# A change to a kernel

A Trainium2 kernel in raw Bass. Each change is traced through the code before it is run; then its result is given, and at the end why.

## The inputs

The reference program's inputs, by name, type and shape:

~~~text
x: float32 [3125, 128]
src: int32 [53125]
dst: int32 [53125]
edge_attr_128: float32 [53125, 128]
edge_attr_64: float32 [53125, 64]
L0_gnn_w1: float32 [320, 128]
L0_gnn_b1: float32 [128]
L0_gnn_w2: float32 [128, 128]
L0_gnn_b2: float32 [128]
L0_gnn_wg: float32 [320, 128]
L0_gnn_bg: float32 [128]
L0_gnn_wu: float32 [256, 128]
L0_gnn_bu: float32 [128]
L1_gnn_W_neigh: float32 [128, 128]
L1_gnn_W_self: float32 [128, 128]
L1_gnn_b_self: float32 [128]
L2_gnn_W1: float32 [128, 128]
L2_gnn_a1s: float32 [128]
L2_gnn_a1d: float32 [128]
L2_gnn_We1: float32 [128, 128]
L2_gnn_ae1: float32 [128]
L2_gnn_b1: float32 [128]
L2_gnn_W2: float32 [128, 128]
L2_gnn_a2s: float32 [128]
L2_gnn_a2d: float32 [128]
L2_gnn_We2: float32 [128, 128]
L2_gnn_ae2: float32 [128]
L2_gnn_b2: float32 [128]
L3_gnn_W_l0: float32 [128, 128]
L3_gnn_b_l0: float32 [128]
L3_gnn_W_r0: float32 [128, 128]
L3_gnn_gamma0: float32 [128]
L3_gnn_beta0: float32 [128]
L3_gnn_W_l1: float32 [128, 128]
L3_gnn_b_l1: float32 [128]
L3_gnn_W_r1: float32 [128, 128]
L3_gnn_gamma1: float32 [128]
L3_gnn_beta1: float32 [128]
~~~

## The kernel

This version passes the check below. Parts that the changes do not touch are left out, as marked.

~~~python
from contextlib import ExitStack, contextmanager, nullcontext
import concourse.bass as bass
from concourse import mybir
ALU = mybir.AluOpType
ACT = mybir.ActivationFunctionType
AX = mybir.AxisListType.X
F32 = mybir.dt.float32
BF16 = mybir.dt.bfloat16
F8 = mybir.dt.float8e4
F16 = mybir.dt.float16
I32 = mybir.dt.int32
P = 128
J = 4
BE = P * J
W = P // 2
LB = 2
UN = 2 * LB
PAIRS = J // 2
WP, WA, WB, OFF = 20, 12, 16, 4
NSB, AT_DENSE = 8, 7
# ... lines 21 to 26 left out
def build_program(nc, a, out):
    N, D = a["x"].shape
    E = a["src"].shape[0]
    DE = a["edge_attr_64"].shape[1]
    assert D == P and DE == P // 2
    NB = -(-E // BE)
    assert NB % UN == 0 and NB <= P
    TAIL = E - (NB - 1) * BE
    TP, TR = TAIL // J, TAIL % J
    assert 0 < TAIL <= BE and TR > 0
    NT = -(-(N + W) // P)
    NODES = NT * P
    FT, FR = N // P, N % P
    ITERS = NB // UN
    STEPS = NB * PAIRS
    SB_BATCHES = NB // NSB
# ... lines 43 to 47 left out
    def sb(name, shape, dt=F32):
        return ctx.enter_context(nc.sbuf_tensor(name, shape, dt))
    def sem(name):
        return ctx.enter_context(nc.semaphore(name))
# ... lines 52 to 79 left out
    bank = [ctx.enter_context(nc.psum_tensor(f"bank{i}", [P, 512], F32)) for i in range(8)]
    ident = sb("ident", [P, P])
# ... lines 82 to 94 left out
    h_sb = sb("h_sb", [P, NT, P])
    y_sb = sb("y_sb", [P, NT, P])
    acc = sb("acc", [P, NODES])
    scratch = sb("scratch", [P, NODES])
# ... lines 99 to 106 left out
    def cut_blocks(sizes, widths, places):
        return [(sum(sizes[:k]), size, widths[k], places[k]) for k, size in enumerate(sizes)]
    SBP, ATP, LEAP, REST = PAIRS * SB_BATCHES, PAIRS * AT_DENSE, NSB - 1, 48
    M_BLOCKS = cut_blocks([SBP] * LEAP + [18, SBP - 18], [416] * LEAP + [292, 136], [0] * (LEAP + 1) + [292])
    A_BLOCKS = cut_blocks([ATP] * LEAP + [ATP // 2] * 2, [232] * LEAP + [120] * 2, [0] * (LEAP + 1) + [120])
    LAST = len(M_BLOCKS)
    M_COLS, A_COLS = [max(at + width for _, _, width, at in blocks) for blocks in (M_BLOCKS, A_BLOCKS)]
# ... lines 114 to 120 stand in the diff
    seg_last = sb("seg_last", [P, NT], I32)
    aux_n = sb("aux_n", [P, NT, 4])
# ... lines 123 to 129 left out
    CHUNK = [slice(t0, t1) for t0, t1 in zip([0] + DONE, DONE)]
    assert len(DONE) == LAST
    FAR = [NB * PAIRS, NSB * ATP, NB * J - 1, NB * PAIRS - 1, 2 * LAST, 2 * LAST, LAST - 1]
# ... lines 133 to 143 left out
    TABS = 3
    table_stored, table_in = [sem(f"table_stored{i}") for i in range(TABS)], [sem(f"table_in{i}") for i in range(2)]
    aux_rows = dram("aux_rows", [NB * BE, 4])
    tables = [dram(f"table{i}", [NODES, P]) for i in range(5)]
    LG = 4
# ... lines 149 to 164 left out
    def flat(t):
        return t.rearrange("p a b -> p (a b)")
    def prologue():
        with phase("pro") as (tmp, sem):
# ... lines 169 to 176 left out
            high = tmp("high", [P, 1])
# ... lines 178 to 190 left out
            at = {}
# ... lines 192 to 282 left out
                    counted("same", dve.tensor_tensor(same_f[:, 1:BE], dst_s[:, 1:BE], dst_s[:, 0:BE - 1], ALU.is_equal))
# ... lines 284 to 300 left out
                    counted("high", dve.tensor_scalar(high[:, :], part0[:, :], float(W), -float(W), ALU.is_ge, ALU.mult))
# ... lines 302 to 307 left out
                    counted("whole", dve.tensor_reduce(whole[:, :], same_f[:, :], AX, ALU.min))
# ... lines 309 to 368 left out
                    def keep(to, frm):
                        for rows in (slice(0, even), slice(even, NB)):
                            sp.dma_start(to(rows), frm(rows)).then_inc(stored, 16)
# ... lines 372 to 480 left out
    GROUP = 4
# ... lines 482 to 490 left out
    def reach(engine, s, n):
        if n > 0:
            engine.wait_ge(s, n)
# ... lines 494 to 541 left out
    def update(name, gate=False):
        with phase(name) as (sb, sem):
            sig = sb("sig", [P, NT, P]) if gate else None
            if gate:
                cnt = sb("cnt", [P, NT])
                turned, windows = sem("turned"), sem("windows")
            a_made, summed = sem("a_made"), sem("summed")
# ... lines 549 to 554 left out
                return CHUNKS[1][0] <= g and (g - CHUNKS[1][0]) % 2 == 1
            with nc.Block() as block:
                @block.sync
                def _(sp):
                    clear_spent(sp)
                    if not gate:
                        for k in range(TABS):
                            sp.wait_ge(table_stored[k], 16 * len(range(k, NSB, TABS)))
                @block.gpsimd
                def _(pool):
                    if gate:
                        for g in range(NG):
                            n = len(GROUPS[g])
# ... lines 568 to 572 left out
                def _(pe):
                    if gate:
                        turn_aux(pe, 1, turned)
                    for g in range(NG):
                        reach(pe, summed, tiles_to(g - ZB) if g >= ZB else 0)
# ... lines 578 to 581 left out
                def _(act):
# ... lines 583 to 591 left out
                    for g in range(NG):
                        if gate:
                            act.wait_ge(summed, tiles_to(g))
# ... lines 595 to 649 left out
        to = acc[:, bass.ds(start, W)]
# ... lines 651 to 654 left out
    def loaded_starts(engine, frm, most=N):
# ... lines 656 to 659 left out
    def self_parts(sem, x_from, w_self, w_neigh, b, spare, xT, flip=False, residual=False, w=None):
# ... lines 661 to 664 left out
        def load(sp):
            sp.dma_start(w[:, 0:P], w_self).then_inc(weights, 16)
            sp.dma_start(w[:, P:2 * P], w_neigh).then_inc(weights, 16)
            sp.dma_start(bias, spread(b)).then_inc(weights, 16)
# ... lines 669 to 684 left out
        def copy(act, g, r=0):
            act.wait_ge(turned, r * NG + g + 1)
            act.copy(xT[:, 0:len(GROUPS[g]) * P], spare[:, 0:len(GROUPS[g]) * P]).then_inc(copied, 1)
# ... lines 688 to 703 left out
        return load, turn_weights, place_weights, turn, copy, multiply, take, [turned, copied, made, taken, joined]
    def gated_pass(w_self, w_neigh, b):
        with phase("gated") as (sb, sem):
# ... lines 707 to 709 left out
            b2_rows = sb("b2_rows", [P, 2, P], BF16)
            ones_b = sb("ones_b", [P, P], BF16)
# ... lines 712 to 726 stand in the diff
            looks_made = sem("looks_made")
            loaded, ready = sem("loaded"), sem("ready")
            ea64_in, ea128_in = [[sem(f"{n}_in{u}") for u in range(UN // LB)] for n in ("ea64", "ea128")]
            relr_in = [sem(f"relr_in{u}") for u in range(UN // LB)]
            q_in = [sem(f"q_in{u}") for u in range(UN)]
            rows_in = [kept_sem(f"gated_rows_in{i}") for i in range(TICKS)]
# ... lines 733 to 739 stand in the diff
            load_self, _, _, turn_self, copy_self, multiply_self, take_self, self_sems = self_parts(
# ... lines 741 to 756 stand in the diff
                engine.sem_inc(ended, 1)
                engine.wait_ge(go, rr + 1)
            with nc.Block() as block:
                @block.sync
                def _(sp):
                    clear_spent(sp)
                    for half in (low, high):
                        sp.dma_start(we[half, 0:P], a["L0_gnn_w1"][2 * P:2 * P + DE, :]).then_inc(loaded, 16)
                        sp.dma_start(we[half, P:2 * P], a["L0_gnn_wg"][2 * P:2 * P + DE, :]).then_inc(loaded, 16)
# ... lines 766 to 768 left out
                    def load_edges(b):
                        u = b // LB % (UN // LB)
                        reach(sp, ea_turned, (b + LB - UN) * PAIRS)
                        for to, name, landed in ((ea64, "edge_attr_64", ea64_in[u]), (ea128, "edge_attr_128", ea128_in[u])):
# ... lines 773 to 775 left out
                            else:
                                e0, at = (NB - 1) * BE, (u + 1) * LB - 1
# ... lines 778 to 826 left out
                def _(pool):
                    with rounds_of(pool) as rr:
                        for q in range(NQ):
                            b, k, u = batch(q)
                            reach(pool, pre_ready, q - TICKS + 1)
# ... lines 832 to 836 left out
                        pool.wait_ge(pre_ready, NQ)
                        next_round(pool, rr)
# ... lines 839 to 845 stand in the diff
                    for l in range(2):
                        mm = pe.transpose(bank[7][:, l * P:(l + 1) * P], we_g[:, l, :], ident[:, :])
# ... lines 848 to 853 stand in the diff
                    def turn_ea(q):
                        b, k, u = batch(q)
                        if k == 0 and b % LB == 0:
# ... lines 857 to 865 stand in the diff
                        pe.wait_ge(eaT_ready, q + 1)
                        if k == 0:
                            pe.wait_ge(hotT_ready, b + 1)
                            pe.wait_ge(q_in[u], (b // UN + 1) * 32)
                        reach(pe, pre_ready, q - 1)
                        for c in range(2):
                            mm = pe.matmul(PRE[q % 2][:, c * 2 * P:(c + 1) * 2 * P], comb[:, u, k, c, :],
                                           wide_q[:, u, c, :], start=True, stop=True)
                        mm.then_inc(made, 1)
                    def turn_silu(q):
# ... lines 876 to 884 stand in the diff
                        reach(pe, msg_ready, q)
                        pe.matmul(M[:, 0:2 * P], ones_b[:, :], flat(b2_rows[:, :, :]), start=True, stop=False,
                                  skip_group_check=True)
                        for c in range(2):
                            mm = pe.matmul(M[:, c * P:(c + 1) * P], siluT[:, q % 2, c, :], w2[:, :], start=False,
                                           stop=True, skip_group_check=True)
                        mm.then_inc(m_made, 1)
                    def sum_up(q):
                        b, k, u = batch(q)
# ... lines 894 to 910 stand in the diff
                                multiply_self(pe, SELF_AT[i - 4])
                            if i < NQ:
                                turn_ea(i)
                            if 0 <= i - 2 < NQ:
                                make_pre(i - 2)
                            if 0 <= i - 4 < NQ:
# ... lines 917 to 924 stand in the diff
                        next_round(pe, rr)
                @block.scalar
                def _(act):
                    def place_eaT(q):
                        b, k, u = batch(q)
# ... lines 930 to 938 stand in the diff
                        act.activation(flat(sig[:, q % 4, :, :]), flat(pre[:, q % 2, :, :]), ACT.Sigmoid).then_inc(sig_ready, 1)
                    def copy_siluT(q):
# ... lines 941 to 963 stand in the diff
                                place_eaT(i)
                            if 0 <= i - 2 < NQ:
# ... lines 966 to 971 stand in the diff
                def _(dve):
                    start_windows(dve, windows)
# ... lines 974 to 981 stand in the diff
                                        .broadcast_to([W, UN, 2 * P])).then_inc(we_placed, 1)
                    link = chain(dve, split)
# ... lines 984 to 988 left out
                    for n in range(3):
                        for c in range(2):
                            dve.tensor_copy(b2_rows[32 * n:32 * n + 1, c, :], b2_part[32 * n:32 * n + 1, n, :]).then_inc(split, 1)
                    dve.wait_ge(windows, 3)
                    dve.wait_ge(ready, 2)
                    def place_hotT(b):
                        u = b % UN
                        if b % LB == 0:
                            dve.wait_ge(relr_in[u // LB], (b // UN + 1) * 32)
                        reach(dve, made, (b - UN + 1) * PAIRS)
                        for c, half in ((0, high), (1, low)):
                            ins = dve.tensor_scalar(comb[half, u, :, c, :], relr[half, u, :].rearrange("n (k p) -> n k p", p=P),
                                                    node[half, 0:1], None, ALU.is_equal)
                        ins.then_inc(hotT_ready, 1)
# ... lines 1003 to 1009 left out
                    def add_pre(q):
                        dve.wait_ge(made, q + 1)
                        dve.wait_ge(rows_in[q % TICKS], rr * (32 * (NQ // TICKS)) + 32 * (q // TICKS + 1))
                        reach(dve, sig_ready, q - 1)
                        reach(dve, silu_ready, q - 1)
                        dve.tensor_tensor(flat(pre[:, q % 2, :, :]), PRE[q % 2][:, :], flat(rows[:, q % TICKS, :, :]),
                                          ALU.add).then_inc(pre_ready, 1)
                    def make_silu(q):
                        dve.wait_ge(sig_ready, q + 1)
                        reach(dve, s_turned, q - 1)
                        dve.tensor_tensor(silu[:, q % 2, :, :], pre[:, q % 2, :, 0:P], sig[:, q % 4, :, 0:P],
                                          ALU.mult).then_inc(silu_ready, 1)
                    def make_hot(b):
                        reach(dve, summed, (b - UN + 1) * PAIRS)
                        dve.tensor_tensor(hot[:, b % UN, :, :], over_chunks(iota), rel[:, b, :]
                                          .rearrange("p (j n) -> p j n", n=1).broadcast_to([P, J, W]), ALU.is_equal).then_inc(hot_ready, 1)
# ... lines 1026 to 1042 stand in the diff
                                place_hotT(i // PAIRS)
                            if 0 <= i - 2 < NQ:
                                add_pre(i - 2)
                            if 0 <= i - 3 < NQ:
                                make_silu(i - 3)
                            if 0 <= i - 4 < NQ and (i - 4) % PAIRS == 0:
# ... lines 1049 to 1056 stand in the diff
                            if i < NQ and i % (LG * PAIRS) == LG * PAIRS - 2:
                                make_looks(i // (LG * PAIRS))
                        dve.wait_ge(added, NB)
# ... lines 1060 to 1062 left out
    def edge_pass(name, sb, sem, table, rows_at, hot_at, finished, weights=None):
        body = UN
        ITERS = NB // body
        GT = body * PAIRS
        HR = 4
        assert NB % body == 0 and body % LB == 0 and body % HR == 0
        idx = sb("r_idx", [P, body, J], I32)
        rows = rows_at.rearrange("p (n c d) -> p n c d", n=GT, c=2)
        hot = hot_at.rearrange("p (h j n) -> p h j n", h=HR, j=J)
        idx_in = [sem(f"r_idx_in{u}") for u in range(body // LB)]
        rows_in = [kept_sem(f"{name}_r_rows_in{i}") for i in range(GT)]
        windows, ready, plain = sem("r_windows"), sem("r_ready"), sem("r_plain")
        hot_ready, added, summed, used = sem("r_hot_ready"), sem("r_added"), sem("r_summed"), sem("r_rows_used")
        SEG = [bank[0], bank[1]]
# ... lines 1077 to 1081 left out
        def only_when(engine):
            R = engine.value_load(rounds[0:1, 0:1], min_val=1, max_val=MAX_ROUNDS)
# ... lines 1084 to 1106 left out
        def by_pe(pe, R):
            def sum_gathered(rr, it, i):
                done(pe, added, batch_of(rr, it, i) - 1)
                done(pe, hot_ready, batch_of(rr, it, i) + 1)
                for k in range(PAIRS):
                    pe.wait_ge(rows_in[i * PAIRS + k], (rr * ITERS + it + 1) * 32)
                    for c in range(2):
                        j, at = 2 * k + c, i * PAIRS + k
                        mm = pe.matmul(SEG[i % 2][:, 0:W], rows[:, at, c, :], hot[:, i % HR, j, :], start=(j == 0),
                                       stop=(j == J - 1), skip_group_check=True)
                    mm.then_inc(used, 1)
                done(pe, used, pair_of(rr, it, i, PAIRS))
                pe.sem_inc(summed, 1)
            steps_of(pe, summed, used)
            with pe.Fori(0, R) as rr:
                with pe.Fori(0, ITERS) as it:
                    for i in range(body):
                        sum_gathered(rr, it, i)
# ... lines 1125 to 1173 left out
    def attention_pass(l, table, rows, rows_in):
        with phase(f"attention{l}") as (sb, sem):
            HB, LR, WR, CR, TB = 4, 4, 3, 4, 3
            hot = scratch[:, 0:HB * J * W].rearrange("p (h j n) -> p h j n", h=HB, j=J)
# ... lines 1178 to 1187 left out
            v, t, nothing, hot_made = sem("v"), sem("t"), sem("nothing"), sem("hot_made")
            aux_in = kept_sem(f"attention{l}_aux_in")
            hot_ready, summed, added, applied = sem("hot_ready"), sem("summed"), sem("added"), sem("applied")
# ... lines 1191 to 1224 left out
            with nc.Block() as block:
# ... lines 1226 to 1284 left out
                def _(pe):
# ... lines 1286 to 1302 left out
                    def apply(k, tiles):
                        first, size, width, at = A_BLOCKS[k]
# ... lines 1305 to 1429 left out
    def thirds(x_from, xs, left, sems):
        cast0, cast1, rest0, rest1 = sems
        def cast(act, g, k):
            if k == 0:
                act.copy(xs[:, cut(g), 0, :], x_from[:, cut(g), :]).then_inc(cast0, 1)
            else:
                act.wait_ge(rest0, g + 1)
                act.copy(xs[:, cut(g), 1, :], left[:, cut(g), :]).then_inc(cast1, 1)
# ... lines 1438 to 1447 left out
    def mean_build(name, table, x_from, w_self, w_neigh, b):
# ... lines 1449 to 1465 stand in the diff
            cast, rest = thirds(x_from, xs, left, (cast0, cast1, rest0, rest1))
            NDD = NB * PAIRS
            SELF = {5 + 6 * g: g for g in range(NG)}
            SPLIT_AT = {2 + 3 * k // 2: PARTS_ORDER[k] for k in range(len(PARTS_ORDER))}
# ... lines 1470 to 1491 stand in the diff
                        store_rows(sp, table, x_from, tabled)
# ... lines 1493 to 1500 left out
                def _(act):
                    def clear(k):
                        first, _, width, at = M_BLOCKS[k]
                        s = home(first)
                        reach(act, applied, s - TABS + 1)
                        if s >= TABS:
                            act.wait_ge(table_stored[s % TABS], 16 * (s // TABS))
                        rest_from, rest_to = at + width - REST, M_COLS if k < LEAP else at + width
                        act.copy(counts[:, s % TABS, :, rest_from:rest_to],
                                 zero[:, 0:1].rearrange("p (a b) -> p a b", a=1).broadcast_to([P, NT, rest_to - rest_from])).then_inc(cleared, 1)
                    def copy_counts(n, values):
                        act.wait_ge(counted, n + 1)
                        if opens(M_BLOCKS, n):
                            act.wait_ge(cleared, sum(block[0] <= n for block in M_BLOCKS))
                        reach(act, copied, n)
                        act.copy(counts[:, home(n) % TABS, :, bass.ds(values[n % SBP], WP)],
                                 BANKS_C[n % CR][:, 0:NT * WP].rearrange("p (t w) -> p t w", w=WP)).then_inc(copied, 1)
                    act.wait_ge(nothing, 1)
# ... lines 1519 to 1533 left out
                def _(pe):
                    def count(n):
# ... lines 1536 to 1544 left out
                        pe.matmul(to[:, :, OFF:WP], lo[:, n % LR, 1, :], wide_b[:, n % WR, :], start=False, stop=True,
                                  skip_group_check=True).then_inc(counted, 1)
                    def apply(k, parts):
                        first, size, width, at = M_BLOCKS[k]
# ... lines 1549 to 1576 left out
                def _(dve):
                    link = chain(dve, v)
                    def make_lo(n):
                        b, k = n // PAIRS, n % PAIRS
                        reach(dve, counted, n - LR + 2)
                        dve.tensor_tensor(lo[:, n % LR, :, :], lo_iota[:, :].rearrange("p (a n) -> p a n", a=1).broadcast_to([P, 2, P]),
                                          src_lo[:, b, 2 * k:2 * k + 2].rearrange("p (j n) -> p j n", n=1).broadcast_to([P, 2, P]),
                                          ALU.is_equal).then_inc(lo_ready, 1)
                    def make_wide(n):
                        b, k = n // PAIRS, n % PAIRS
                        reach(dve, counted, n - WR + 1)
                        dve.tensor_scalar(wide_a[:, n % WR, :], code_iota[:, 0:NT * WA], code[:, b, 2 * k:2 * k + 1], None, ALU.is_equal)
                        dve.tensor_scalar(wide_b[:, n % WR, :], code_iota[:, :], code[:, b, 2 * k + 1:2 * k + 2], None, ALU.is_equal).then_inc(wide_ready, 1)
                    def make_onto(b):
                        reach(dve, counted, PAIRS * (b - XR) + PAIRS + 1)
# ... lines 1592 to 1597 stand in the diff
                        to = acc[:, bass.ds(start, width)]
                        dve.wait_ge(applied, k + 1)
                        if k == 0:
                            dve.wait_ge(acc_clear, 1)
                        reach(dve, added, k)
                        dve.tensor_tensor(to, to, BANKS_D[k % 2][:, 0:width], ALU.add).then_inc(added, 1)
# ... lines 1604 to 1609 left out
                    dve.memset(zero[:, :], 0.0).then_inc(nothing, 1)
# ... lines 1611 to 1616 left out
                    for k, w, size, n in block_steps(M_BLOCKS):
                        if n is not None and n + AHEAD < NDD:
                            make_lo(n + AHEAD)
# ... lines 1620 to 1625 stand in the diff
                            dve.wait_ge(rest1, SELF[n - 3] + 1)
                            take_self(dve, SELF[n - 3])
                        if n == FLAG_AT:
                            look_for_general()
# ... lines 1630 to 1635 stand in the diff
                        fall_dve(dve, R)
    def norm_chunks(name, sb, sem, x):
# ... lines 1638 to 1664 left out
    def mean_passes():
        with phase("mean3") as (sb, sem):
# ... lines 1667 to 1675 left out
            added, applied, a_made, summed = sem("added"), sem("applied"), sem("a_made"), sem("summed")
# ... lines 1677 to 1700 left out
            with nc.Block() as block:
# ... lines 1702 to 1741 left out
                def _(act):
# ... lines 1743 to 1748 left out
                    def split(c):
# ... lines 1750 to 1769 left out
                def _(pe):
                    def apply(l, k, parts):
                        _, _, width, at = M_BLOCKS[k]
# ... lines 1773 to 1901 left out
    def attend(l, x_from, table, rows, rows_in, a_s, a_d):
# ... lines 1903 to 1905 left out
        NGR, CH, HR, LB_ = NLG, LC, 9, 4
        with phase(f"attend{l}") as (sb, sem):
# ... lines 1908 to 1911 left out
            if l == 1:
                upto, every, spare_at = sb("upto", [P, P]), sb("every", [P, P]), sb("spare_at", [P, NT])
                inner, outer, start, last_f = [sb(n, [P, NT]) for n in ("inner", "outer", "start", "last_f")]
                seg_parts, ends_made, ends_taken, numbered, seg_ready = [sem(n) for n in ("seg_parts", "ends_made", "ends_taken", "numbered", "seg_ready")]
            res, tab = sb("res", [P, NT]), sb("tab", [P, 3, NT], BF16)
            hot_lo, mask, kept = sb("hot_lo", [P, HR, LG * BE], F8), sb("mask", [P, HR, CH, NT], BF16), sb("kept", [P, 2, CH, NT])
            found = sb("found", [P, NB * J])
            ae_s, alpha, ad_in = sb("ae_s", [NB, BE]), sb("alpha", [NB, BE]), sb("ad_in", [NB, BE])
            run = sb("run", [NB, BE])
# ... lines 1921 to 1932 left out
            with nc.Block() as block:
                @block.sync
                def _(sp):
                    clear_spent(sp)
                    sp.dma_start(wa[:, 0:P], a[f"L2_gnn_W{l}"]).then_inc(weights, 16)
                    for k, side in enumerate("sd"):
                        sp.dma_start(att[:, k:k + 1], a[f"L2_gnn_a{l}{side}"].rearrange("(p a) -> p a", a=1)).then_inc(weights, 16)
                    def load_lows(g):
                        reach(sp, looked, g - HR + 1)
                        sp.dma_start(hot_lo[:, g % HR, :], low_hots[g, :, :]).then_inc(low_in[g % HR], 16)
                        reach(sp, kept_ready, g - HR + 1)
                        sp.dma_start(flat(mask[:, g % HR, :, :]), high_masks[g, :, :]).then_inc(low_in[g % HR], 16)
                    for g in range(HR):
                        load_lows(g)
                    for g in range(2, N3, 3):
                        sp.wait_ge(h_ready, g + 1)
                        t0, t1 = G3[g - 2][0], G3[g][-1] + 1
                        sp.dma_start(by_tile(table[t0 * P:t1 * P, :]), h_sb[:, t0:t1, :]).then_inc(table_out, 16)
                    for g in range(HR, NGR):
                        load_lows(g)
                @block.gpsimd
                def _(pool):
# ... lines 1955 to 1958 left out
                    if l == 1:
                        pool.wait_ge(seg_ready, 1)
# ... lines 1961 to 1973 left out
                def _(pe):
# ... lines 1975 to 1980 left out
                    def turn_carry(n):
                        at = ends[n][2]
# ... lines 1983 to 2066 left out
                def _(dve):
                    link = chain(dve, v)
                    split = chain(dve, parts)
# ... lines 2070 to 2162 left out
    def settle_attention(l, a_s, a_d):
        with phase(f"gat{l}") as (sb, sem):
# ... lines 2165 to 2173 left out
            TB = 4
# ... lines 2175 to 2308 left out
~~~

## The check

Each version is built for the chip and then run in the instruction-level simulator with its race detector on. The run must end, and the outputs must be finite and agree with the reference within bounds. A version can fail by a data race, a semaphore race, a deadlock, NaN or inf, wrong values, a read of memory that it has not written, or a refusal by the build. The simulator fills memory that was never written with NaN and refuses most reads of bytes that still belong to an earlier tile.

## Change 1, to the kernel above

~~~diff
--- before.py
+++ after.py
@@ -114,7 +114,11 @@
     assert max(M_COLS, A_COLS) <= 512 and LAST == len(A_BLOCKS)
     place_m, origin_m = sb("place_m", [1, NB * PAIRS], I32), sb("origin_m", [1, LAST], I32)
     place_a, origin_a = sb("place_a", [1, NSB * ATP], I32), sb("origin_a", [1, LAST], I32)
+    OWN = [i for i in range(10) if i % 2]
+    BY_PE = [i for i in range(SB_BATCHES) if i not in OWN]
+    assert BY_PE == [0, 2, 4, 6, 8, 10, 11, 12]
     ae_v, ae = sb("ae_v", [P, 2]), sb("ae", [P, 2, NB, J])
+    ae_w = sb("ae_w", [P, 2, P])
     w_tab, w_c = sb("w_tab", [P, NB, J]), sb("w_c", [P, NB, J])
     same_f, whole = sb("same_f", [NB, BE]), sb("whole", [NB, 1])
     ex, seg_max, ae_e = sb("ex", [NB, BE]), sb("seg_max", [NB, BE]), sb("ae_e", [NB, BE])
@@ -712,15 +716,15 @@
             ea64 = sb("ea64", [P, UN, J, DE])
             relr = sb("relr", [P, UN, BE // 2])
             comb, wide_q = sb("comb", [P, UN, PAIRS, 2, P]), sb("wide_q", [P, UN, 2, 2 * P])
-            hot, fold, seg_s = sb("hot", [P, UN, J, W]), sb("fold", [P, W]), sb("seg_s", [P, 2, P + 1])
+            hot, hot_b = sb("hot", [P, UN, J, W]), sb("hot_b", [P, UN, J, W], BF16)
             TRN = 6
             ea128 = flat(h_sb[:, :, :])[:, J * P:J * P + UN * J * P].rearrange("p (b j d) -> p b j d", b=UN, j=J)
             eaT = sb("eaT", [P, TRN, 2, P])
-            we_g, we_T, ae_c = sb("we_g", [P, 2, P]), sb("we_T", [P, 2, P]), sb("ae_c", [P, 2])
+            we_g, we_T, ae_c, ae_b = sb("we_g", [P, 2, P]), sb("we_T", [P, 2, P]), sb("ae_c", [P, 2]), sb("ae_b", [P, 2, P])
             ae_in, ae_turned, ae_taken, ae_made = [sem(n) for n in ("ae_in", "ae_turned", "ae_taken", "ae_made")]
             rows = sb("rows", [P, TICKS, 2, 2 * P])
             pre, sig = sb("pre", [P, 2, 2, 2 * P]), sb("sig", [P, 4, 2, 2 * P])
-            silu, siluT, msg = sb("silu", [P, 2, 2, P]), sb("siluT", [P, 2, 2, P]), sb("msg", [P, 2, 2, P + 1])
+            silu, siluT, msg = sb("silu", [P, 2, 2, P]), sb("siluT", [P, 2, 2, P]), sb("msg", [P, 2, 2, P])
             ids, low_hot = sb("ids", [P, 2, LG * BE], BF16), sb("low_hot", [P, 2, LG * BE], F8)
             high_mask = sb("high_mask", [P, 2, LC, NT], BF16)
             ids_in, looks_kept = [sem(f"ids_in{u}") for u in range(2)], [sem(f"looks_kept{u}") for u in range(2)]
@@ -733,7 +737,7 @@
             windows = sem("windows")
             ea_turned, made, s_turned, m_made, summed = sem("ea_turned"), sem("pre_made"), sem("s_turned"), sem("m_made"), sem("summed")
             eaT_ready, sig_ready, sT_ready = sem("eaT_ready"), sem("sig_ready"), sem("sT_ready")
-            seg_ready, folded, split, we_placed = sem("seg_ready"), sem("folded"), sem("split"), sem("we_placed")
+            hot_b_ready, split, we_placed = sem("hot_b_ready"), sem("split"), sem("we_placed")
             pre_ready, silu_ready, msg_ready = sem("pre_ready"), sem("silu_ready"), sem("msg_ready")
             hot_ready, hotT_ready, added = sem("hot_ready"), sem("hotT_ready"), sem("added")
             ended, go = sem("ended"), sem("go")
@@ -741,16 +745,17 @@
                 sem, x_sb, w_self, w_neigh, b, bank[7], flat(cur[:, 0:GROUP, :]))
             SELF_AT = {16 + 8 * g: g for g in range(NG)}
             per_round = [*self_sems, *ids_in, *looks_kept, looks_made, *ea64_in, *ea128_in, *relr_in, *q_in, ea_turned, made, s_turned, m_made, summed, eaT_ready, sig_ready, sT_ready,
-                         seg_ready, folded, pre_ready, silu_ready, msg_ready, hot_ready, hotT_ready, added]
+                         hot_b_ready, pre_ready, silu_ready, msg_ready, hot_ready, hotT_ready, added]
             PRE = [bank[0], bank[1]]
             SEG = [bank[2], bank[3]]
             EAT, ST, M = bank[4], bank[5], bank[6]
             low, high = slice(0, W), slice(W, P)
-            FEATS, DEGREES = slice(2 * P, 2 * P + W), slice(2 * P + W, 3 * P)
             NQ = NB * PAIRS
             BACK = UN * PAIRS
             def batch(q):
                 return q // PAIRS, q % PAIRS, q // PAIRS % UN
+            def by_pe(b):
+                return b % SB_BATCHES in BY_PE
             def rounds_of(engine):
                 return engine.Fori(0, engine.value_load(rounds[0:1, 0:1], min_val=1, max_val=MAX_ROUNDS))
             def next_round(engine, rr):
@@ -839,7 +844,7 @@
                 @block.tensor
                 def _(pe):
                     pe.wait_ge(loaded, 16 * 6)
-                    pe.wait_ge(ready, 5)
+                    pe.wait_ge(ready, 3)
                     pe.wait_ge(split, 5 + 6)
                     pe.wait_ge(we_placed, 2)
                     pe.wait_ge(ae_in, 16 * 4)
@@ -848,6 +853,7 @@
                     mm.then_inc(ae_turned, 1)
                     pe.wait_ge(ae_taken, 1)
                     for l in range(2):
+                        pe.matmul(bank[7][:, l * P:(l + 1) * P], ae_b[:, l, :], we_T[:, l, :], start=True, stop=True)
                         mm = pe.matmul(bank[7][:, (2 + l) * P:(2 + l) * P + 1], we_T[:, l, :], ae_c[:, l:l + 1], start=True, stop=True)
                     mm.then_inc(ae_made, 1)
                     pe.wait_ge(ae_taken, 2)
@@ -857,9 +863,10 @@
                             for landed in (ea64_in, ea128_in):
                                 pe.wait_ge(landed[u // LB], 16 * (b // UN + 1 + (2 if b + LB == NB else 0)))
                         reach(pe, eaT_ready, q)
-                        pe.transpose(EAT[:, 0:P], ea64[:, u, 2 * k:2 * k + 2, :].rearrange("p j d -> p (j d)"), ident[:, :])
-                        for c in range(2):
-                            mm = pe.transpose(EAT[:, (1 + c) * P:(2 + c) * P], ea128[:, u, 2 * k + c, :], ident[:, :])
+                        mm = pe.transpose(EAT[:, 0:P], ea64[:, u, 2 * k:2 * k + 2, :].rearrange("p j d -> p (j d)"), ident[:, :])
+                        if by_pe(b):
+                            for c in range(2):
+                                mm = pe.transpose(EAT[:, (1 + c) * P:(2 + c) * P], ea128[:, u, 2 * k + c, :], ident[:, :])
                         mm.then_inc(ea_turned, 1)
                     def make_pre(q):
                         b, k, u = batch(q)
@@ -876,9 +883,10 @@
                         pe.wait_ge(silu_ready, q + 1)
                         reach(pe, sT_ready, q)
                         for c in range(2):
-                            pe.transpose(ST[:, c * P:(c + 1) * P], silu[:, q % 2, c, :], ident[:, :])
-                        for c in range(2):
-                            mm = pe.matmul(ST[:, 2 * (P + c):2 * (P + c) + 2], eaT[:, q % TRN, c, :], ae_v[:, :], start=True, stop=True)
+                            mm = pe.transpose(ST[:, c * P:(c + 1) * P], silu[:, q % 2, c, :], ident[:, :])
+                        if by_pe(q // PAIRS):
+                            for c in range(2):
+                                mm = pe.matmul(ST[:, 2 * (P + c):2 * (P + c) + 2], eaT[:, q % TRN, c, :], ae_v[:, :], start=True, stop=True)
                         mm.then_inc(s_turned, 1)
                     def make_msg(q):
                         pe.wait_ge(sT_ready, q + 1)
@@ -894,17 +902,19 @@
                         pe.wait_ge(msg_ready, q + 1)
                         if k == 0:
                             pe.wait_ge(hot_ready, b + 1)
+                            pe.wait_ge(hot_b_ready, b + 1)
                             reach(pe, added, b - 1)
-                        for c, half in ((0, low), (1, high)):
-                            mm = pe.matmul(SEG[b % 2][half, 0:P + 1], hot[:, u, 2 * k + c, :], msg[:, q % 2, c, :],
-                                           start=(k == 0), stop=(k == PAIRS - 1), skip_group_check=True)
+                        for c in range(2):
+                            j = 2 * k + c
+                            pe.matmul(SEG[b % 2][:, 0:W], msg[:, q % 2, c, :], hot[:, u, j, :],
+                                      start=(j == 0), stop=(j == J - 1), skip_group_check=True)
+                        for c in range(2):
+                            j = 2 * k + c
+                            mm = pe.matmul(SEG[b % 2][:, W:2 * W], ones_b[:, :], hot_b[:, u, j, :],
+                                           start=False, stop=(j == J - 1), skip_group_check=True)
                         mm.then_inc(summed, 1)
-                    def fold_halves(b):
-                        pe.wait_ge(seg_ready, b + 1)
-                        pe.matmul(SEG[b % 2][:, FEATS], seg_s[:, b % 2, 0:P], fold[:, :], start=True, stop=True)
-                        pe.matmul(SEG[b % 2][0:1, DEGREES], seg_s[:, b % 2, P:P + 1], fold[:, :], start=True, stop=True).then_inc(folded, 1)
                     with rounds_of(pe) as rr:
-                        for i in range(NQ + 7):
+                        for i in range(NQ + 6):
                             if i in SELF_AT:
                                 turn_self(pe, SELF_AT[i])
                             if i - 4 in SELF_AT:
@@ -917,8 +927,6 @@
                                 turn_silu(i - 4)
                             if 0 <= i - 5 < NQ:
                                 make_msg(i - 5)
-                            if i > 7 and (i - 7) % PAIRS == PAIRS - 1:
-                                fold_halves((i - 7) // PAIRS)
                             if 0 <= i - 6 < NQ:
                                 sum_up(i - 6)
                         pe.wait_ge(summed, NQ)
@@ -930,9 +938,11 @@
                         act.wait_ge(ea_turned, q + 1)
                         reach(act, made, q - BACK + 1)
                         act.copy(comb[low, u, k, 0, :], EAT[low, 0:P])
-                        act.copy(comb[high, u, k, 1, :], EAT[high, 0:P])
-                        reach(act, s_turned, q - TRN + 1)
-                        act.copy(flat(eaT[:, q % TRN, :, :]), EAT[:, P:3 * P]).then_inc(eaT_ready, 1)
+                        ins = act.copy(comb[high, u, k, 1, :], EAT[high, 0:P])
+                        if by_pe(b):
+                            reach(act, s_turned, q - TRN + 1)
+                            ins = act.copy(flat(eaT[:, q % TRN, :, :]), EAT[:, P:3 * P])
+                        ins.then_inc(eaT_ready, 1)
                     def sigmoid(q):
                         act.wait_ge(pre_ready, q + 1)
                         reach(act, msg_ready, q - 3)
@@ -941,23 +951,25 @@
                         act.wait_ge(s_turned, q + 1)
                         reach(act, m_made, q - 1)
                         b, k, _ = batch(q)
-                        act.copy(ae[:, :, b, 2 * k:2 * k + 2], ST[:, 2 * P:2 * P + 4].rearrange("p (c l) -> p l c", l=2))
+                        if by_pe(b):
+                            act.copy(ae[:, :, b, 2 * k:2 * k + 2], ST[:, 2 * P:2 * P + 4].rearrange("p (c l) -> p l c", l=2))
                         act.copy(flat(siluT[:, q % 2, :, :]), ST[:, 0:2 * P]).then_inc(sT_ready, 1)
-                    def keep_sums(b):
-                        act.wait_ge(summed, (b + 1) * PAIRS)
-                        reach(act, folded, b - 1)
-                        act.copy(seg_s[:, b % 2, :], SEG[b % 2][:, 0:P + 1]).then_inc(seg_ready, 1)
+                    def halve_hot(b):
+                        act.wait_ge(hot_ready, b + 1)
+                        reach(act, summed, (b - UN + 1) * PAIRS)
+                        act.copy(hot_b[:, b % UN, :, :], hot[:, b % UN, :, :]).then_inc(hot_b_ready, 1)
                     for l in range(2):
                         act.dma_start(we_g[:, l, :], a[f"L2_gnn_We{l + 1}"]).then_inc(ae_in, 16)
                         act.dma_start(ae_c[:, l:l + 1], a[f"L2_gnn_ae{l + 1}"].rearrange("(p a) -> p a", a=1)).then_inc(ae_in, 16)
+                    act.wait_ge(ae_in, 16 * 4)
+                    act.copy(ae_b[:, :, :], ae_c[:, :].rearrange("p (k n) -> p k n", n=1).broadcast_to([P, 2, P]))
                     act.wait_ge(ae_turned, 1)
                     act.copy(flat(we_T[:, :, :]), bank[7][:, 0:2 * P]).then_inc(ae_taken, 1)
                     act.wait_ge(ae_made, 1)
+                    act.copy(flat(ae_w[:, :, :]), bank[7][:, 0:2 * P])
                     act.copy(ae_v[:, :], bank[7][:, 2 * P:4 * P:P]).then_inc(ae_taken, 1)
                     with rounds_of(act) as rr:
-                        for i in range(NQ + 7):
-                            if i > 7 and (i - 7) % PAIRS == PAIRS - 1:
-                                keep_sums((i - 7) // PAIRS)
+                        for i in range(NQ + 5):
                             if i - 1 in SELF_AT:
                                 copy_self(act, SELF_AT[i - 1])
                             if i < NQ:
@@ -966,6 +978,8 @@
                                 sigmoid(i - 2)
                             if 0 <= i - 4 < NQ:
                                 copy_siluT(i - 4)
+                            if 0 <= i - 5 < NQ and (i - 5) % PAIRS == 0:
+                                halve_hot((i - 5) // PAIRS)
                         act.wait_ge(sT_ready, NQ)
                         next_round(act, rr)
                 @block.vector
@@ -974,8 +988,6 @@
                     dve.memset(acc[:, :], 0.0).then_inc(ready, 1)
                     dve.memset(scratch[0:1, :], 0.0).then_inc(ready, 1)
                     dve.memset(ones_b[:, :], 1.0).then_inc(ready, 1)
-                    dve.memset(msg[:, :, :, P:P + 1], 1.0).then_inc(ready, 1)
-                    dve.tensor_tensor(fold[:, :], ident[:, low], ident[:, high], ALU.add).then_inc(ready, 1)
                     dve.wait_ge(loaded, 16 * 6)
                     for c, half in ((0, low), (1, high)):
                         dve.tensor_copy(wide_q[half, :, c, :], we[half, :].rearrange("p (a d) -> p a d", a=1)
@@ -1026,17 +1038,17 @@
                     def gate_msg(q):
                         dve.wait_ge(m_made, q + 1)
                         reach(dve, summed, q - 1)
-                        dve.tensor_tensor(msg[:, q % 2, :, 0:P], M[:, 0:2 * P].rearrange("p (c d) -> p c d", c=2),
+                        dve.tensor_tensor(msg[:, q % 2, :, :], M[:, 0:2 * P].rearrange("p (c d) -> p c d", c=2),
                                           sig[:, q % 4, :, P:2 * P], ALU.mult).then_inc(msg_ready, 1)
                     def add(b, start):
-                        dve.wait_ge(folded, b + 1)
+                        dve.wait_ge(summed, (b + 1) * PAIRS)
                         reach(dve, added, b)
                         to = acc[:, bass.ds(start, W)]
-                        dve.tensor_tensor(to, to, SEG[b % 2][:, FEATS], ALU.add)
+                        dve.tensor_tensor(to, to, SEG[b % 2][:, 0:W], ALU.add)
                         to = scratch[0:1, bass.ds(start, W)]
-                        dve.tensor_tensor(to, to, SEG[b % 2][0:1, DEGREES], ALU.add).then_inc(added, 1)
+                        dve.tensor_tensor(to, to, SEG[b % 2][0:1, W:2 * W], ALU.add).then_inc(added, 1)
                     with rounds_of(dve) as rr:
-                        for i in range(NQ + 9):
+                        for i in range(NQ + 8):
                             if i - 6 in SELF_AT:
                                 take_self(dve, SELF_AT[i - 6])
                             if i < NQ and i % PAIRS == 0:
@@ -1049,8 +1061,8 @@
                                 make_hot((i - 4) // PAIRS)
                             if 0 <= i - 5 < NQ:
                                 gate_msg(i - 5)
-                            if 0 <= i - 8 < NQ and (i - 8) % PAIRS == PAIRS - 1:
-                                b = (i - 8) // PAIRS
+                            if 0 <= i - 7 < NQ and (i - 7) % PAIRS == PAIRS - 1:
+                                b = (i - 7) // PAIRS
                                 if b % 8 == 0:
                                     values = loaded_starts(mybir.EngineType.DVE, base[0:1, b:b + 8])
                                 add(b, values[b % 8])
@@ -1449,17 +1461,21 @@
         with phase(name) as (sb, sem):
             xs, counts = sb("xs", [P, NT, 3, P], BF16), sb("counts", [P, TABS, NT, M_COLS], BF16)
             left = y_sb
-            LR, WR, XR, CR = 5, 4, 3, 4
+            LR, WR, XR, CR, ER = 5, 4, 3, 4, 6
             lo = sb("lo", [P, LR, 2, P], BF16)
             wide_a, wide_b = sb("wide_a", [P, WR, NT * WA], BF16), sb("wide_b", [P, WR, NT * WB], BF16)
             onto, zero = sb("onto", [P, XR, PAIRS, NT], BF16), sb("zero", [P, 1])
             most, flag = sb("most", [1, 1]), sb("flag", [1, 1], I32)
+            ea128 = scratch[:, 0:ER * J * P].rearrange("p (b j d) -> p b j d", b=ER, j=J)
+            NOWN = len(OWN) * NSB
+            prod = flat(h_sb[:, :, :])[:, 0:2 * 2 * J * P].rearrange("p (u l j d) -> p u l j d", u=2, l=2, j=J)
             BANKS_D, BANKS_C = [bank[0], bank[1]], bank[2:2 + CR]
             acc_clear, cleared, v = sem("acc_clear"), sem("cleared"), sem("v")
             cast0, cast1, rest0, rest1 = sem("cast0"), sem("cast1"), sem("rest0"), sem("rest1")
             added, applied = sem("added"), sem("applied")
-            nothing = sem("nothing")
+            nothing, own_ready = sem("nothing"), sem("own_ready")
             lo_ready, wide_ready, onto_ready, counted, copied = sem("lo_ready"), sem("wide_ready"), sem("onto_ready"), sem("counted"), sem("copied")
+            ea_in = [sem(f"ea_in{u}") for u in range(ER)]
             load_self, _, _, turn_self, copy_self, multiply_self, take_self, self_sems = self_parts(
                 sem, x_from, w_self, w_neigh, b, bank[1], flat(cur[:, 0:GROUP, :]), residual=True)
             self_taken = self_sems[3]
@@ -1470,22 +1486,39 @@
             assert len(SPLIT_AT) == len(PARTS_ORDER)
             FLAG_AT, CLEAR_AT = 45, 40
             assert 2 + max(SPLIT_AT) < SBP and max(SELF) + 4 < 2 * SBP
+            def own_due(n):
+                return [n // SBP * len(OWN) + k for k, i in enumerate(OWN) if i * PAIRS == n % SBP]
+            def own_batch(n):
+                return n // len(OWN) * SB_BATCHES + OWN[n % len(OWN)]
             def home(n):
                 return min(n // SBP, NSB - 1)
             def finished(engine):
                 engine.wait_ge(added, LAST)
+                engine.wait_ge(own_ready, NOWN)
             flagged, tabled = sem("flagged"), sem("tabled")
             only_when, fall_sp, fall_pool, fall_pe, fall_dve = edge_pass(
                 name, sb, sem, table, flat(h_sb[:, :, :])[:, 0:2 * UN * PAIRS * P], scratch[:, 0:4 * J * W], finished)
             with nc.Block() as block:
                 @block.sync
                 def _(sp):
+                    def load(n):
+                        reach(sp, own_ready, n - ER + 1)
+                        sp.dma_start(ea128[:, n % ER, :, :], a["edge_attr_128"][own_batch(n) * BE:(own_batch(n) + 1) * BE, :]
+                                     .rearrange("(p j) d -> p j d", j=J)).then_inc(ea_in[n % ER], 16)
                     def keep(s):
                         sp.wait_ge(copied, (s + 1) * SBP)
                         sp.dma_start(count_tabs[s, :, :], flat(counts[:, s % TABS, :, :])).then_inc(table_stored[s % TABS], 16)
+                    for n in range(ER):
+                        load(n)
                     load_self(sp)
                     clear_spent(sp)
-                    for s in range(NSB):
+                    kept = 0
+                    for n in range(ER, NOWN):
+                        load(n)
+                        if (n - ER) // len(OWN) > kept:
+                            keep(kept)
+                            kept += 1
+                    for s in range(kept, NSB):
                         keep(s)
                     sp.wait_ge(flagged, 1)
                     with only_when(sp) as R:
@@ -1592,6 +1625,15 @@
                         dve.tensor_tensor(onto[:, b % XR, :, :], lo_iota[:, 1:NT + 1].rearrange("p (a n) -> p a n", a=1).broadcast_to([P, PAIRS, NT]),
                                           next_code[:, b, :].rearrange("p (j n) -> p j n", n=1).broadcast_to([P, PAIRS, NT]),
                                           ALU.is_equal).then_inc(onto_ready, 1)
+                    def sum_own(n):
+                        b = own_batch(n)
+                        dve.wait_ge(ea_in[n % ER], 16 * (n // ER + 1))
+                        reach(dve, own_ready, n - 1)
+                        for l in range(2):
+                            for j in range(J):
+                                ins = dve.scalar_tensor_tensor(out=prod[:, n % 2, l, j, :], in0=ea128[:, n % ER, j, :], scalar=1.0, in1=ae_w[:, l, :],
+                                                               op0=ALU.mult, op1=ALU.mult, accum_out=ae[:, l, b, j:j + 1])
+                        ins.then_inc(own_ready, 1)
                     def add_dense(k):
                         width = M_BLOCKS[k][2]
                         start = dve.value_load(origin_m[0:1, k:k + 1], min_val=0, max_val=NODES - width)
@@ -1620,6 +1662,9 @@
                             make_wide(n + AHEAD)
                             if (n + AHEAD) % PAIRS == 0 and (n + AHEAD) // PAIRS > 1:
                                 make_onto((n + AHEAD) // PAIRS)
+                        if n is not None:
+                            for at in own_due(n):
+                                sum_own(at)
                         if n is not None and n - 1 in SPLIT_AT:
                             rest(dve, *SPLIT_AT[n - 1])
                         if n is not None and n - 3 in SELF:
@@ -1630,6 +1675,7 @@
                         if k >= 2 and w == 3:
                             add_dense(k - 2)
                     add_dense(LAST - 1)
+                    dve.wait_ge(own_ready, NOWN)
                     dve.wait_ge(added, LAST)
                     dve.wait_ge(flagged, 1)
                     with only_when(dve) as R:
~~~

### Trace

1. Hunks in order.
- Global: `OWN`, `BY_PE`, new `ae_w` [P,2,P].
- Gated buffers: `fold` and `seg_s` go, `hot_b` and `ae_b` arrive, `msg` loses its ones column.
- Gated semaphores: `seg_ready` and `folded` go, `hot_b_ready` arrives, also in `per_round`.
- PE preamble: `ready` 5 becomes 3, and a matmul makes the `ae_w` rows in bank 7.
- `turn_ea`, `turn_silu`: 128-wide edge work only if `by_pe(b)`.
- `sum_up`: features to `SEG[b % 2][:, 0:W]`, degrees to `W:2*W`; the fold is gone.
- ACT: conditional copies, `halve_hot`, `ae_b` and `ae_w` copies.
- DVE: two ready increments go; `add` runs at i-7 and waits on `summed`.
- `mean_build`: `ea128` in `scratch`, `prod` in `h_sb`, `own_ready`, six `ea_in`, SP loads mixed with `keep`, `sum_own` on DVE.

2. Constants. The assertion on `BY_PE` needs `SB_BATCHES` = 13: 0, 2, 4, 6, 8, 10, 11, 12 matches. Then NB = 104, SBP = 26, NOWN = 40. Tail batch 103 has 103 % 13 = 12, so PE keeps it, and the largest own batch is 7*13+9 = 100, a full one.

3. Is the preamble count still met? `ready` is incremented by the `acc`, `scratch` and `ones_b` memsets, three in all; PE waits for 3, and DVE's own wait of 2 is met. Nothing printed uses `fold` any more.

4. `ae_w`. ACT waits `ae_in` 64, writes `ae_b` by broadcasting `ae_c`, then copies `we_T` and increments `ae_taken`. The Trainium skill's PSUM page says the ScalarE queue is strict FIFO, and the increment is on a later ACT instruction, so PE's `ae_taken` 1 covers `ae_b`. The matmul gives sum over k of `ae_c[k]*we_T[k,n]` on every row, the same dot product as `ae_v`. Outputs lie at columns 0:256, 256 and 384 of bank 7. Each start clears bits, not data, and none accumulates. ACT copies `ae_w`, then `ae_v` with `ae_taken` 2, before PE reuses the bank. Closed.

5. Do two groups in one SEG bank damage each other? For k=0, j=0 has `start=True` on columns 0:64 over all 128 partitions; j=1 adds. The ones matmuls at columns 64:128 have `start=False`: j=0 finds clear bits and overwrites, j=1 adds. For k=1 nothing starts. The Trainium skill's PSUM page gives exactly this idiom: one start per bank and disjoint columns. Output is [128,64] for both; both operands of each matmul share a dtype (F32 pair, BF16 pair), and zeros and ones are exact in BF16. `acc` gets msg-transposed times hot, feature by node, as before.

6. SEG reuse. DVE `add(b)` waits `summed` >= 2(b+1). PE at batch b waits `added` >= b-1, which includes batch b-2's second tensor_tensor, the last reader of that bank. For b=2 it waits for 1. Closed on both sides.

7. `hot` and `hot_b` slots. `halve_hot(4)` waits `hot_ready` 5 and `summed` 2, so slot 0 of `hot_b` has been read. `make_hot(4)` waits `summed` 2; PE's batch 0 sum had waited `hot_b_ready` 1, so ACT's read of `hot` slot 0 was over. The last halving is at i = NQ+3, inside range(NQ+5). PE waits the increment before ending the round, so the clear is ordered.

8. Does the loop deadlock? Batch b: DVE `make_hot` at i=2b+4, ACT halve at 2b+5, PE sum at 2b+6. ACT at 2b+5 first needs pre_ready of 2b+3, made by DVE at 2b+5 from PE at 2b+5. PE's `added` b-1 comes from DVE at 2b+4, which needs PE no later than 2b+4. No cycle. The last add is at i = NQ+6 < NQ+8.

9. Skipped batches, e.g. b=1: `turn_ea(2)` still increments once on its one transpose, and `place_eaT` increments on the second comb copy. `eaT` slot q%6 is written only when `s_turned` >= q-5, so its earlier user is finished. EAT is rewritten only after `eaT_ready` q. Counts hold for every q.

10. Own batches in the mean phase. `own_due`: n=2 gives own 0 (batch 1), n=18 gives 4 (batch 9), n=28 gives 5 (batch 14), n=200 gives 39 (batch 100). All 40 once. `ae` at the others was written by ACT, so all 104 batches are filled. `sum_own(n)` waits `ea_in[n%6]` at 16*(n//6+1); `load(n)` waits `own_ready` n-5, so one DMA is in flight per slot. `prod` slot n%2 is guarded by `own_ready` n-1. Layout `(p j) d` matches `[p, l, b, j]`. Operands are F32 SBUF with equal start quadrants, `accum_out` is [P,1]; that it sums is what the form suggests, though no printed line proves it.

11. SP order against `counts`. `keep(0)` follows `load(11)`, which waits `own_ready` 6 (DVE step 28); ACT needs it from n=65. `keep(1)` follows `load(16)`, `own_ready` 11, step 54, needed at 91. `keep(4)` follows `load(31)`, `own_ready` 26, step 132, needed at 169. At the end n=36 issues `keep(5)` and the tail loop does 6 and 7. No cycle.

12. `scratch` and `h_sb`. `ER*J*P` is 3072 columns of `scratch`, and `prod` takes 0:2048 of `h_sb`. The fallback reuses both only after `finished`, which now waits `own_ready` 40, and DVE waits it too. Question: does `cur[:, 0:GROUP, :]`, the 512-column `xT`, share bytes with `h_sb`? The gated phase starts `ea128` at column J*P = 512 of `h_sb`, which would fit such an alias; ACT writing `xT` and DVE writing `prod` slot 0 could then touch the same bytes, with no order between them traced here. The definition of `cur` is left out, as is the origin of `x_from`. This stays open.

13. Space. Gated adds 2048+1024+1024 and drops 256+1032+16: net 2792 bytes per partition. The mean phase adds only `ae_w`. The total cannot be formed. Semaphores grow by seven in the mean phase and fall by one in the gated phase.

14. Forecast. No printed line breaks. The riskiest new access is `prod` in `h_sb`: its own reuse is closed by `reach(dve, own_ready, n - 1)` and the fallback by `engine.wait_ge(own_ready, NOWN)`, while its possible overlap with `xT` is undecided. A pass is expected; a data race there is the main alternative.

Verdict before the run: it passes the check (chance of passing: 66 in 100).

### Result

The version passed the check. It also gave the right result on a Trainium2 chip.

## Why change 1 passed

A near version failed with a data race:

~~~text
RaceCondition: Single-core race (core 0)
WRITE(scratch) without proper synchronization with prior op WRITE(scratch) that updates mean1_ea_in2 to 32, but this WRITE only waited on mean1_ea_in2 >= 16. Both are SDMA packets (numbered per (queue, engine) ring, over the whole run, in the order their producers registered them): prior is packets on HWDGE queue of SP (qSPDynamicHW) engines 0,1,2,3,4,5,6,7,8,9,10,11,12,13,14,15 (#546 on engine 0); current is packets on HWDGE queue of SP (qSPDynamicHW) engines 0,1,2,3,4,5,6,7,8,9,10,11,12,13,14,15 (#549 on engine 0): same ring (engine 0), but no packet from #546 up to (not including) #549 carr [cut]
[cut]
~~~

From that version to this one (the hunks that bear on the fault; 2 others are left out):

~~~diff
--- before.py
+++ after.py
@@ -1473,5 +1476,5 @@
             nothing, own_ready = sem("nothing"), sem("own_ready")
             lo_ready, wide_ready, onto_ready, counted, copied = sem("lo_ready"), sem("wide_ready"), sem("onto_ready"), sem("counted"), sem("copied")
-            ea_in = [sem(f"ea_in{u}") for u in range(ER // LB)]
+            ea_in = [sem(f"ea_in{u}") for u in range(ER)]
             load_self, _, _, turn_self, copy_self, multiply_self, take_self, self_sems = self_parts(
                 sem, x_from, w_self, w_neigh, b, bank[1], flat(cur[:, 0:GROUP, :]), residual=True)
@@ -1486,6 +1489,4 @@
             def own_due(n):
                 return [n // SBP * len(OWN) + k for k, i in enumerate(OWN) if i * PAIRS == n % SBP]
-            def own_before(b):
-                return b // SB_BATCHES * len(OWN) + sum(i < b % SB_BATCHES for i in OWN)
             def own_batch(n):
                 return n // len(OWN) * SB_BATCHES + OWN[n % len(OWN)]
@@ -1501,30 +1502,19 @@
                 @block.sync
                 def _(sp):
-                    def load(i):
-                        if i >= ER:
-                            reach(sp, own_ready, own_before(i + LB - ER))
-                        u = i // LB % (ER // LB)
-                        if i + LB < NB:
-                            sp.dma_start(ea128[:, u * LB:(u + 1) * LB, :, :], a["edge_attr_128"][i * BE:(i + LB) * BE, :]
-                                         .rearrange("(b p j) d -> p b j d", p=P, j=J)).then_inc(ea_in[u], 16)
-                        else:
-                            e0, at = (NB - 1) * BE, (u + 1) * LB - 1
-                            sp.dma_start(ea128[:, u * LB:at, :, :], a["edge_attr_128"][e0 - (LB - 1) * BE:e0, :]
-                                         .rearrange("(b p j) d -> p b j d", p=P, j=J)).then_inc(ea_in[u], 16)
-                            sp.dma_start(ea128[0:TP, at, :, :], a["edge_attr_128"][e0:e0 + TP * J, :]
-                                         .rearrange("(p j) d -> p j d", j=J)).then_inc(ea_in[u], 16)
-                            sp.dma_start(ea128[TP:TP + 1, at, 0:TR, :], a["edge_attr_128"][e0 + TP * J:E, :]
-                                         .rearrange("(p j) d -> p j d", p=1)).then_inc(ea_in[u], 16)
+                    def load(n):
+                        reach(sp, own_ready, n - ER + 1)
+                        sp.dma_start(ea128[:, n % ER, :, :], a["edge_attr_128"][own_batch(n) * BE:(own_batch(n) + 1) * BE, :]
+                                     .rearrange("(p j) d -> p j d", j=J)).then_inc(ea_in[n % ER], 16)
                     def keep(s):
                         sp.wait_ge(copied, (s + 1) * SBP)
                         sp.dma_start(count_tabs[s, :, :], flat(counts[:, s % TABS, :, :])).then_inc(table_stored[s % TABS], 16)
-                    for i in range(0, ER, LB):
-                        load(i)
+                    for n in range(ER):
+                        load(n)
                     load_self(sp)
                     clear_spent(sp)
                     kept = 0
-                    for i in range(ER, NB, LB):
-                        load(i)
-                        if (i - ER) // SB_BATCHES > kept:
+                    for n in range(ER, NOWN):
+                        load(n)
+                        if (n - ER) // len(OWN) > kept:
                             keep(kept)
                             kept += 1
@@ -1638,9 +1628,9 @@
                     def sum_own(n):
                         b = own_batch(n)
-                        dve.wait_ge(ea_in[b // LB % (ER // LB)], 16 * (b // ER + 1 + (2 if b // LB * LB + LB == NB else 0)))
+                        dve.wait_ge(ea_in[n % ER], 16 * (n // ER + 1))
                         reach(dve, own_ready, n - 1)
                         for l in range(2):
                             for j in range(J):
-                                ins = dve.scalar_tensor_tensor(out=prod[:, n % 2, l, j, :], in0=ea128[:, b % ER, j, :], scalar=1.0, in1=ae_w[:, l, :],
+                                ins = dve.scalar_tensor_tensor(out=prod[:, n % 2, l, j, :], in0=ea128[:, n % ER, j, :], scalar=1.0, in1=ae_w[:, l, :],
                                                                op0=ALU.mult, op1=ALU.mult, accum_out=ae[:, l, b, j:j + 1])
                         ins.then_inc(own_ready, 1)
~~~

The likeliest place to break was the reuse of an `ea128` slot by the next DMA. `load(n)` runs `reach(sp, own_ready, n - ER + 1)`. The increment to n-5 is made by `sum_own(n - 6)`, after its wait on the same `ea_in[n % ER]` at 16 * (n // ER), counted in the n of `load(n)`: the full count of `load(n - 6)`. So every load has a consumer that waits for its full count before its slot is rewritten.

The near version loaded batches in pairs into three double slots, including pairs with no batch in `OWN`. Slot 2 took batches 4 and 5, then 10 and 11, then 16 and 17. Batches 10 and 11 belong to `BY_PE`, so no `sum_own` waited for `ea_in2` at 32. The load at i = 16 asked only for `own_before(12)` = 5, reached by batch 9 on slot 1. The last wait on `ea_in2` was batch 5's, at 16.

The message gives those numbers: the prior write "updates mean1_ea_in2 to 32", the later one "only waited on mean1_ea_in2 >= 16". The batch numbers come from the code.

The deciding rule is the message's. The Trainium skill's DMA page agrees: two DMAs on one engine and queue are not ordered, and the completion semaphore is the ordering available.

The trace in hindsight. Step 10 decided it: all 40 own batches are loaded once and consumed once, and `load(n)` waits for `own_ready` n-5, so a slot has one DMA in flight. Step 11's order of loads and `keep` holds on recount.

The result settles step 12's doubt for the simulator run: no race was reported on `prod` in `h_sb`, though the definition of `cur` is left out. It also bears out step 10's guess that `accum_out` sums, and step 13's unformed space total. The separate chip run gave the right result; it does not prove every ordering there. Step 14 ranked `prod` as riskiest, while the near version's fault was in the `ea128` loads that step 10 had closed.

To carry over. When DMA loads are prefetched into rotating slots and only some batches are consumed on the waiting engine, check for every load that the next write of its slot is ordered after its completion, skipped batches included.
